# A change to a kernel

A Trainium2 kernel in raw Bass. Each change is traced through the code before it is run; then its result is given, and at the end why.

## The inputs

From the reference program:

~~~python
kernel_name = 'mk_early_fusion_d1_tok_img256_r4_aef951'
~~~

The reference program's inputs, by name, type and shape:

~~~text
x: float32 [4, 64, 56, 56]
txt: float32 [4, 77, 64]
L0_tok_W1: float32 [576, 64]
L0_tok_b1: float32 [64]
L0_tok_W2: float32 [64, 576]
L0_tok_b2: float32 [576]
L0_tok_W3: float32 [576, 64]
L0_tok_b3: float32 [64]
L0_attn_W_Q: float32 [64, 64]
L0_attn_W_V: float32 [64, 64]
L0_attn_W_O: float32 [64, 64]
L0_ffn_gate_w: float32 [64, 8]
L0_ffn_gate_b: float32 [8]
L0_ffn_W1: float32 [8, 64, 128]
L0_ffn_b1: float32 [8, 128]
L0_ffn_W2: float32 [8, 128, 64]
L0_ffn_b2: float32 [8, 64]
~~~

## The kernel

This version passes the check below. Parts that the changes do not touch are left out, as marked.

~~~python
from contextlib import ExitStack
import numpy as np
import concourse.bass as bass
from concourse import mybir
ALU = mybir.AluOpType
ACT = mybir.ActivationFunctionType
AX = mybir.AxisListType
F32 = mybir.dt.float32
F32R = mybir.dt.float32r
B, C, HW, TXT = 4, 64, 56, 77
PW = HW + 2
SEQ = HW * HW + TXT
TP = 2 * HW
UR = 8
UN = UR * HW
UT = UN // TP
UPI = HW // UR
UNITS = B * UPI
TI = UPI * UT
TT = TI + 1
NT = B * TT
NU = NT // UT
XA_IMG = 3424
XH_IMG = 3368
STEP = UR * PW
CHUNKS = 5
E, HID = 8, 128
LEVELS = 3
EPS_LN, EPS_L2, EPS_VAR = 1e-5, 1e-8, 1e-6
SCALE = 1.0 / 8.0
PSTEPS = UNITS
def haar_rows():
    cols = []
    for j in range(LEVELS):
        bc = 2 ** j
# ... lines 36 to 45 left out
STARTS, HAAR = haar_rows()
NSEG = len(STARTS)
NF = NSEG - 1
NV = NF + 1
NSUM = TT + NF
def rho_schedule():
    low, out = 1e-9, []
    while low < 1 - 1e-7:
        r = 2 / (1 + low)
        out.append(r)
        low = 1 - (1 - r * low) ** 2
    return out + [1.0] * (PSTEPS - len(out))
SMALL = {}
TABLE = {}
# ... lines 60 to 64 left out
NSMALL = _at
# ... lines 66 to 71 left out
NTABLE = _at
WORK = 5008 + NTABLE
def make_tables():
    f = np.float32
    small = np.zeros((128, NSMALL), f)
    def put(arr, spans, name, value):
        a, b = spans[name]
        value = np.asarray(value, f).reshape(len(value), -1)
        arr[:value.shape[0], a:b] = value
# ... lines 81 to 83 left out
    put(small, SMALL, "rho", np.tile(np.array(rho_schedule())[None], (128, 1)))
    put(small, SMALL, "basis", HAAR @ HAAR.T)
    put(small, SMALL, "ones", np.ones((128, C)))
    put(small, SMALL, "rank", np.tile(np.arange(E, 0, -1)[None], (128, 1)))
# ... lines 88 to 122 left out
def is_zero(m):
    return isinstance(m, int) and m == 0
def build(nc, pair, txt, tok_w1, tok_b1, tok_w2, tok_b2, tok_w3, tok_b3, wq, wq_t, wv, wo_t,
          gate_w, gate_b, ffn_w1, ffn_b1, ffn_w2, ffn_b2, small, table, seg_rows, out):
    ctx = ExitStack()
    with ctx:
        def sb(name, cols, dt=F32):
            return ctx.enter_context(nc.sbuf_tensor(name, [128, cols], dt))
        def sem(name):
            return ctx.enter_context(nc.semaphore(name))
        h = sb("h", NT * C)
        vx = sb("vx", 2 * NT * C)
        stack = sb("stack", 4 * XH_IMG + UN, F32R)
        work = sb("work", WORK)
        wts = sb("wts", 3584, F32R)
        w3_sb = sb("w3_sb", CHUNKS * C)
# ... lines 139 to 144 left out
        ps = ctx.enter_context(nc.psum_tensor("ps", [128, 8, 512], F32))
        def sm(name, rows=128):
            a, b = SMALL[name]
            return small_sb[0:rows, a:b]
        tb0 = WORK - NTABLE
        def tab(name, rows=TP):
            a, b = TABLE[name]
            return work[0:rows, tb0 + a:tb0 + b]
        def grid(ap, inner):
            return ap.rearrange("p (t c) -> p t c", c=inner)
        ident = sm("ident")
        b1_sb = bias[:, 0:1]
        b2_sb = bias[:, 1:1 + CHUNKS]
        eb1_sb = bias[:, 6:6 + E]
        b3_sb = bias[0:TP, 14:14 + C]
        gb_sb = bias[0:TP, 78:78 + E]
        pin = work[:, tb0:tb0 + 9 * C]
        xa = vx[:, 0:B * XA_IMG]
        xh = stack[:, 0:B * XH_IMG]
        hl = stack[:, B * XH_IMG:B * XH_IMG + UN]
        gates = work[:, 0:CHUNKS * UN]
        gated = work[:, CHUNKS * UN:2 * CHUNKS * UN]
        w1_raw = work[:, 0:9 * 128]
        w2_raw = work[:, 9 * 128:14 * 128]
        w1h, w1l = wts[:, 0:1152], wts[:, 1152:2304]
        w2h, w2l = wts[:, 2304:2944], wts[:, 2944:3584]
        qkvh, qkvl = wts[:, 0:256], wts[:, 256:512]
        gwhl = wts[:, 2048:2048 + 2 * E]
# ... lines 173 to 204 left out
        NR = TT * B * NV
# ... lines 206 to 234 left out
        prob, pick, keep, cand, last_p = (vx[0:TP, g0 + i * 928:g0 + (i + 1) * 928] for i in range(5))
        cw = vx[0:TP, g0 + 5 * 928:g0 + 6 * 928]
        cw_t = vx[:, 0:8 * TP]
        gtop, gsum = stat[0:TP, 0:NT], stat[0:TP, NT:2 * NT]
        act_g = [vx[:, 1024 + i * UN:1024 + (i + 1) * UN] for i in range(4)]
        wy = vx[0:TP, 3072:3072 + 2048]
        wsum = vx[0:TP, 5120:5376]
        carry_rows = nc.dram_tensor("carry_rows", [B, TT, C], F32, kind="Internal").ap()
        names = """d_small d_tokw d_img0 d_img1 d_img2 d_img3 d_txt d_pin d_table d_segr d_rows d_carry d_ffnw d_ffn2 d_out
        z_text w_split x_hi x_up x_lo h1_ps h1_relu h1_step hl_ready s_ps s_sig u_ready o_ps o_out
        p_init p_chain x_ready p_ps r_ready xn_ps w_ps w_hi w_ready
        ln1 ln1_root ln2 ln2_root ln_bn
        q_cen q_xn q_hi q_lo q_tps q_t q_ps q_sb q_sq q_qk q_dots q_root q_small q_invs q_segw q_cos q_sin q_rot
        q_rsum q_vsum q_racc q_vacc
        f_ps f_sb f_dve f_far f_carry f_vhi f_vsb f_exp f_pow f_dhi f_dw
        y_dwr y_dps y_dwt y_ps y_far y_self y_self2 y_sum y_h y_bn y_out y_bnc
        g_cen g_xn g_hi g_lo g_tps g_t g_ps g_gate g_logit g_w g_whi g_ew g_dve g_exp g_cwps g_cwt g_bps g_bias
        e_h e_g e_y e_used e_red e_out""".split()
        s = {n: sem(n) for n in names}
        block = ctx.enter_context(nc.Block())
        d_img = [s["d_img0"], s["d_img1"], s["d_img2"], s["d_img3"]]
        def tiles(buf, start, n, inner=C):
            return grid(buf[:, bass.ds(start * inner, n * inner)], inner)
        def window(buf, lo, hi, off):
            return buf[lo:hi, bass.ds(off, STEP)].rearrange("p (r w) -> p r w", w=PW)[:, :, 0:HW]
        def tile_major(buf, width):
            return buf.rearrange("p (t c) -> p t c", c=width)
        def spread(ap, n):
            return ap.unsqueeze(2).to_broadcast([ap.shape[0], ap.shape[1], n])
        def rope_table(name, r, text):
            if text:
                return tab(name)[:, TI * 32:TT * 32].unsqueeze(1).unsqueeze(1).to_broadcast([TP, UT, 4, 32])
            return tab(name)[:, bass.ds(r * 32, UT * 32)].rearrange("p (t d) -> p t d", d=32).unsqueeze(2)\
                .to_broadcast([TP, UT, 4, 32])
        def rows_of(buf, j, text, inner=C):
            if text:
                return grid(buf[0:TP, B * TI * inner:NT * inner], inner)
            return buf[0:TP, 0:B * TI * inner].rearrange("p (b t c) -> p b t c", b=B, c=inner)[:, :, bass.ds(j, 1), :]\
                .rearrange("p b o c -> p b (o c)")
        @block.sync
        def _(sp):
            sp.dma_start(small_sb[:, :], small).then_inc(s["d_small"], 16)
            sp.dma_start(w1_raw, tok_w1).then_inc(s["d_tokw"], 16)
            sp.dma_start(w2_raw, tok_w2).then_inc(s["d_tokw"], 16)
            sp.dma_start(xa[:, 0:XA_IMG], pair[0]).then_inc(s["d_img0"], 16)
            sp.dma_start(b1_sb, tok_b1).then_inc(s["d_tokw"], 16)
            sp.dma_start(b2_sb, tok_b2).then_inc(s["d_tokw"], 16)
            sp.dma_start(w3_sb[:, :], tok_w3).then_inc(s["d_tokw"], 16)
            sp.dma_start(b3_sb, tok_b3).then_inc(s["d_tokw"], 16)
            sp.dma_start(eb1_sb, ffn_b1).then_inc(s["d_tokw"], 16)
            sp.dma_start(gb_sb, gate_b).then_inc(s["d_tokw"], 16)
            sp.dma_start(a_in, wq).then_inc(s["d_pin"], 16)
            sp.dma_start(a_tt, wq_t).then_inc(s["d_pin"], 16)
            sp.dma_start(wv_sb, wv).then_inc(s["d_pin"], 16)
            sp.dma_start(wo_sb, wo_t).then_inc(s["d_pin"], 16)
            for b in range(1, B):
                sp.dma_start(xa[:, b * XA_IMG:(b + 1) * XA_IMG], pair[b]).then_inc(d_img[b], 16)
            sp.wait_ge(s["z_text"], 1)
            for b in range(B):
                k = B * TI + b
                sp.dma_start(h[0:TXT, k * C:(k + 1) * C], txt[b]).then_inc(s["d_txt"], 16)
            sp.wait_ge(s["o_ps"], UNITS)
            sp.wait_ge(s["w_ps"], 1)
            sp.dma_start(work[:, tb0:tb0 + NTABLE], table).then_inc(s["d_table"], 16)
            sp.wait_ge(s["q_xn"], NU)
            sp.dma_start(segr, seg_rows).then_inc(s["d_segr"], 16)
            sp.wait_ge(s["f_carry"], 1)
            sp.dma_start(carry_rows.rearrange("b t c -> t b c"), carry.rearrange("t (b c) -> t b c", c=C))\
              .then_inc(s["d_rows"], 16)
            sp.wait_ge(s["d_rows"], 16)
            crow = vals[TP:TP + 1, :]
            sp.dma_start(crow[:, 0:B * TI * C].rearrange("o (b k) -> o b k", b=B),
                         carry_rows[:, 0:TI, :].rearrange("(o b) t c -> o b (t c)", o=1)).then_inc(s["d_carry"], 16)
            sp.dma_start(crow[:, B * TI * C:NT * C].rearrange("o (b c) -> o b c", b=B),
                         carry_rows[:, TI:TT, :].rearrange("(o b) t c -> o b (t c)", o=1)).then_inc(s["d_carry"], 16)
            sp.wait_ge(s["y_out"], TT)
            sp.wait_ge(s["y_bnc"], TT)
            sp.dma_start(gw_raw, gate_w).then_inc(s["d_ffnw"], 16)
            sp.dma_start(ew1_raw, ffn_w1).then_inc(s["d_ffnw"], 16)
            sp.dma_start(ew2_sb, ffn_w2).then_inc(s["d_ffn2"], 16)
            sp.dma_start(eb2_blk, ffn_b2).then_inc(s["d_ffn2"], 16)
            out_rows = out.rearrange("b s c -> (b s) c")
            with sp.Fori(0, UNITS) as m:
                sp.wait_ge(s["e_out"], m + 1)
                b = m // UPI
                dst = out_rows[bass.ds(m * UN + b * TXT, UN), :].rearrange("(t p) c -> p t c", p=TP)
                sp.dma_start(dst, tiles(h[0:TP, :], m * UT, UT)).then_inc(s["d_out"], 16)
            sp.wait_ge(s["e_out"], NU)
            for b in range(B):
                k = B * TI + b
                sp.dma_start(out[b, HW * HW:SEQ, :], h[0:TXT, k * C:(k + 1) * C]).then_inc(s["d_out"], 16)
            sp.wait_ge(s["d_out"], 16 * (UNITS + B))
        def wait(eng, name, value):
            if not (isinstance(value, int) and value <= 0):
                eng.wait_ge(s[name], value)
        def pipeline(eng, body, units, lead, lag):
            first = lag + 3 + (lag + 3) % 2
            pairs = (units - lead - first) // 2
            end = first + 2 * pairs
            for i in range(-lead, first):
                body(i, i % 2, lambda u: 0 <= u < units)
            with eng.Fori(first // 2, end // 2) as j:
                body(2 * j, 0, lambda u: True)
                body(2 * j + 1, 1, lambda u: True)
            for i in range(end, units + lag):
                body(i, i % 2, lambda u: 0 <= u < units)
        def tile_stats(eng, k):
            return eng.bn_stats(bn[:, bass.ds(k * 6, 6)], h[0:TP, bass.ds(k * C, C)])
        def norm_stats(eng, name, step0):
            count = [step0]
            def then(ins):
                count[0] += 1
                ins.then_inc(s[name], 1)
                eng.wait_ge(s[name], count[0])
# ... lines 349 to 354 left out
            then(eng.scalar_tensor_tensor(out=vare, in0=rstd, scalar=C / 4.0, in1=vare, op0=ALU.mult, op1=ALU.add))
            eng.tensor_scalar(vare, vare, 1.0 / C, EPS_LN, ALU.mult, ALU.add).then_inc(s[name], 1)
            eng.wait_ge(s[name + "_root"], 1)
            count[0] += 1
# ... lines 359 to 364 left out
        def _(pe):
            def conv(off, last=False):
                n = 0
                for w in (w1h, w1l):
                    for tap in range(9):
                        mm = pe.matmul(ps[:, 0, 0:UN], w[:, tap * 128:(tap + 1) * 128],
                                       window(xh, 0, 128, off + (tap // 3) * PW + tap % 3),
                                       start=(n == 0), stop=(n == 17))
                        n += 1
                mm.then_inc(s["h1_ps"], 1)
            pe.wait_ge(s["w_split"], 4)
            pe.wait_ge(s["x_hi"], 1)
            pe.wait_ge(s["x_lo"], 1)
            conv(0)
            pe.wait_ge(s["d_pin"], 64)
            pe.wait_ge(s["d_small"], 16)
            pe.matmul(ps[0:C, 7, 0:C], a_t, a_t, start=True, stop=True).then_inc(s["p_init"], 1)
            pe.wait_ge(s["p_chain"], 1)
            pe.transpose(ps[0:1, 7, 64:128], rowsum, ident[0:C, 0:C]).then_inc(s["p_init"], 1)
            pe.wait_ge(s["p_chain"], 2)
            pe.matmul(ps[0:C, 7, 128:129], sm("ones", 1)[:, 0:C], rowmax[0:1, :], start=True, stop=True)\
              .then_inc(s["p_init"], 1)
            def unit(n, last):
                pe.wait_ge(s["hl_ready"], n + 1)
                for k in range(CHUNKS):
                    pe.matmul(ps[:, 1 + k, 0:UN], w2h[:, k * 128:(k + 1) * 128], hl, start=True, stop=False)
                    pe.matmul(ps[:, 1 + k, 0:UN], w2l[:, k * 128:(k + 1) * 128], hl, start=False, stop=True)\
                      .then_inc(s["s_ps"], 1)
                pe.wait_ge(s["x_ready"], n + 1)
                pe.matmul(ps[:, 7, 0:C], a_tt, xx, start=True, stop=True).then_inc(s["p_ps"], 1)
                if not last:
                    b = (n + 1) // UPI
                    pe.wait_ge(s["x_hi"], b + 1)
                    pe.wait_ge(s["x_lo"], b + 1)
                    conv((n + 1) * STEP + b * (XH_IMG - UPI * STEP))
                pe.wait_ge(s["r_ready"], n + 1)
                pe.matmul(ps[:, 7, 128:192], xtx, resid, start=True, stop=True)
                pe.matmul(ps[0:C, 7, 64:128], resid, xt, start=True, stop=True)\
                  .then_inc(s["xn_ps"], 1)
                pe.wait_ge(s["u_ready"], CHUNKS * n + CHUNKS)
                for t in range(UT):
                    for k in range(CHUNKS):
                        mm = pe.matmul(ps[0:TP, 6, t * C:(t + 1) * C],
                                       gated[:, k * UN + t * TP:k * UN + (t + 1) * TP],
                                       w3_sb[:, k * C:(k + 1) * C], start=(k == 0), stop=(k == CHUNKS - 1))
                mm.then_inc(s["o_ps"], 1)
            with pe.Fori(0, UNITS - 1) as n:
                unit(n, False)
            unit(UNITS - 1, True)
            pe.wait_ge(s["x_ready"], UNITS + 1)
            pe.matmul(ps[:, 0, 0:C], sm("dup_i", C), a_in, start=True, stop=True)
            pe.matmul(ps[:, 0, C:2 * C], sm("dup_i", C), xt, start=True, stop=True)
            pe.matmul(ps[:, 0, 2 * C:3 * C], wv_sb, wo_sb, start=True, stop=True)
            pe.matmul(ps[:, 0, 3 * C:4 * C], wv_sb, wo_sb, start=True, stop=True).then_inc(s["w_ps"], 1)
            def attention(i, p, live):
                q = 1 - p
                if live(i + 1):
                    m = i + 1
                    wait(pe, "q_t", m + 1)
                    if is_zero(m):
                        pe.wait_ge(s["w_ready"], 1)
                    wait(pe, "q_sb", m)
                    for t in range(UT):
                        for n, w in enumerate((qkvh, qkvl)):
                            mm = pe.matmul(ps[0:TP, 3 + t // 2, t % 2 * 256:t % 2 * 256 + 256],
                                           tok_t[q][:, t * TP:(t + 1) * TP], w, start=(n == 0), stop=(n == 1))
                    mm.then_inc(s["q_ps"], 1)
                if live(i - 2):
                    m = i - 2
                    text = isinstance(m, int) and m == NU - 1
                    wait(pe, "q_rot", m + 1)
                    wait(pe, "q_segw", m + 1)
                    wait(pe, "q_racc", m - 1)
                    for t in range(UT):
                        o = ps[:, 5 + 2 * p, t * 18:(t + 1) * 18] if text else ps[:, 5 + 2 * p, 0:18]
                        mm = pe.matmul(o, rot[p][:, t * 128:(t + 1) * 128], segw[p][:, t * 18:(t + 1) * 18],
                                       start=(text or t == 0), stop=(text or t == UT - 1))
                    mm.then_inc(s["q_rsum"], 1)
                if live(i + 2):
                    m = i + 2
                    wait(pe, "q_lo", m + 1)
                    wait(pe, "q_t", m - 1)
                    for t in range(UT):
                        mm = pe.transpose(ps[:, 1 + p, t * TP:(t + 1) * TP],
                                          tok_hl[p][:, t * 128:(t + 1) * 128].bitcast(F32), ident[0:TP, 0:TP])
                    mm.then_inc(s["q_tps"], 1)
                if live(i):
                    m = i
                    text = isinstance(m, int) and m == NU - 1
                    r = TI if text else m % UPI * UT
                    wait(pe, "q_sb", m + 1)
                    wait(pe, "q_vacc", m - 1)
                    for t in range(UT):
                        j = r if text else r + t
                        o = ps[0:C, 6 * p, t * NSUM:(t + 1) * NSUM] if text else ps[0:C, 6 * p, 0:NSUM]
                        mm = pe.matmul(o, qkv[p][:, t, 128:192], tab("sums")[:, bass.ds(j * NSUM, NSUM)],
                                       start=(text or t == 0), stop=(text or t == UT - 1))
                    mm.then_inc(s["q_vsum"], 1)
# ... lines 463 to 553 left out
            def hidden(m, e):
                pe.matmul(ps[:, e % 4, 0:UN], ew1h[:, e * HID:(e + 1) * HID], all_t[:, bass.ds(m * UN, UN)],
                          start=True, stop=False)
                pe.matmul(ps[:, e % 4, 0:UN], ew1l[:, e * HID:(e + 1) * HID], all_t[:, bass.ds(m * UN, UN)],
                          start=False, stop=True).then_inc(s["e_h"], 1)
# ... lines 559 to 574 left out
            hidden(0, 1)
            experts(0, True, False)
            with pe.Fori(1, NU - 1) as m:
                experts(m, False, False)
            experts(NU - 1, False, True)
        @block.scalar
        def _(act):
            def round_image(b):
                act.wait_ge(d_img[b], 16)
                act.activation(xh[0:C, b * XH_IMG:b * XH_IMG + PW * PW],
                               xa[0:C, b * XA_IMG + PW:b * XA_IMG + PW + PW * PW], ACT.Copy).then_inc(s["x_hi"], 1)
            def hidden_layer(n):
                act.wait_ge(s["h1_ps"], n + 1)
                act.activation(hid, ps[:, 0, 0:UN], ACT.Relu, bias=b1_sb).then_inc(s["h1_relu"], 1)
            def gates_of(n):
                for k in range(CHUNKS):
                    act.wait_ge(s["s_ps"], CHUNKS * n + k + 1)
                    act.activation(gates[:, k * UN:(k + 1) * UN], ps[:, 1 + k, 0:UN], ACT.Sigmoid,
                                   bias=b2_sb[:, k:k + 1]).then_inc(s["s_sig"], 1)
            act.wait_ge(s["d_small"], 16)
            act.activation(tiny, sm("two_i")[:, 0:1], ACT.Sigmoid)
            round_image(0)
            act.wait_ge(s["d_tokw"], 128)
            hidden_layer(0)
            for b in range(B):
                gates_of(b * UPI)
                hidden_layer(b * UPI + 1)
                if b + 1 < B:
                    round_image(b + 1)
# ... lines 604 to 609 left out
            def attention(i, p, live):
                q = 1 - p
                if live(i - 1):
                    wait(act, "q_dots", i)
                    wait(act, "q_invs", i - 2)
                    act.activation(root_u[q].rearrange("p (t c) -> p t c", c=2), dots_u[q][:, :, 0:2], ACT.Sqrt)\
                       .then_inc(s["q_root"], 1)
                if live(i + 1):
                    m = i + 1
                    wait(act, "q_tps", m + 1)
                    wait(act, "q_ps", m - 1)
                    act.activation(tok_t[q], ps[:, 1 + q, 0:UN], ACT.Copy).then_inc(s["q_t"], 1)
                if live(i):
                    wait(act, "q_sb", i + 1)
                    wait(act, "q_dots", i - 1)
                    act.activation(prod[p][:, :, 0:128], qkv[p][:, :, 0:128], ACT.Square).then_inc(s["q_sq"], 1)
                if live(i + 2):
                    m = i + 2
                    wait(act, "q_xn", m + 1)
                    wait(act, "q_tps", m - 1)
                    act.activation(tile_major(tok_hl[p], 128)[:, :, 0:C], tile_major(xn[p], C), ACT.Copy)\
                       .then_inc(s["q_hi"], 1)
                if live(i + 1):
                    m = i + 1
                    ps_u = ps[0:TP, 3:5, :].rearrange("p b (t c) -> p b t c", c=256)
                    wait(act, "q_ps", m + 1)
                    wait(act, "q_vsum", m - 1)
                    wait(act, "q_rot", m - 1)
                    act.activation(qkv[q].rearrange("p (b t) c -> p b t c", b=2), ps_u[:, :, :, 0:192], ACT.Copy)
                    act.activation(vals[0:TP, bass.ds(m * UT * C, UT * C)].rearrange("p (b t c) -> p b t c", b=2, c=C),
                                   ps_u[:, :, :, 128:192], ACT.Copy).then_inc(s["q_sb"], 1)
            pipeline(act, attention, NU, 2, 3)
            act.wait_ge(s["f_pow"], 1)
# ... lines 643 to 646 left out
            def attend(i, p, live):
                q = 1 - p
                if live(i + 1):
                    wait(act, "y_dps", i + 2)
                    wait(act, "y_ps", i)
                    act.activation(dwT[q], ps[:, q, 0:TP], ACT.Copy).then_inc(s["y_dwt"], 1)
                if live(i + 2):
                    wait(act, "y_dps", i + 1)
                    act.activation(grid(dwr[p], 64), dhl[:, bass.ds((i + 2) * 64, 64)].unsqueeze(1)
                                   .to_broadcast([TP, 2, 64]), ACT.Copy).then_inc(s["y_dwr"], 1)
                if live(i - 1):
                    m = i - 1
# ... lines 659 to 687 left out
            with act.Fori(0, NU) as m:
                for e in range(E):
                    act.wait_ge(s["e_h"], E * m + e + 1)
                    act.activation(act_g[e % 4], ps[:, e % 4, 0:UN], ACT.Gelu, bias=eb1_sb[:, e:e + 1])\
                       .then_inc(s["e_g"], 1)
        @block.gpsimd
        def _(pool):
            pool.memset(h[0:TP, B * TI * C:NT * C], 0.0).then_inc(s["z_text"], 1)
            pool.wait_ge(s["z_text"], 1)
            for b in range(1, B):
                pool.wait_ge(s["x_up"], b + 1)
                up = xh[C:128, b * XH_IMG:b * XH_IMG + PW * PW]
                pool.tensor_tensor(up, xa[C:128, b * XA_IMG:b * XA_IMG + PW * PW], up.bitcast(F32),
                                   ALU.subtract).then_inc(s["x_lo"], 1)
            pool.wait_ge(s["x_lo"], B)
            pool.wait_ge(s["d_table"], 16)
            def attention(i, p, live):
                if live(i):
                    text = isinstance(i, int) and i == NU - 1
                    wait(pool, "q_sb", i + 1)
                    wait(pool, "q_dots", i - 1)
                    pool.tensor_tensor(prod[p][:, :, 128:192], qkv[p][:, :, 0:64], qkv[p][:, :, 64:128], ALU.mult)\
                        .then_inc(s["q_qk"], 1)
                    wait(pool, "q_rot", i - 1)
                    pool.tensor_tensor(mcos[p], qkv[p][:, :, 0:128].rearrange("p t (g d) -> p t g d", d=32),
                                       rope_table("cos", TI if text else i % UPI * UT, text), ALU.mult)\
                        .then_inc(s["q_cos"], 1)
                if live(i + 2):
                    wait(pool, "q_hi", i + 3)
                    t3 = tile_major(tok_hl[p], 128)
                    pool.tensor_tensor(t3[:, :, C:128], tile_major(xn[p], C), t3[:, :, 0:C].bitcast(F32),
                                       ALU.subtract).then_inc(s["q_lo"], 1)
            pipeline(pool, attention, NU, 2, 3)
            pool.wait_ge(s["f_dw"], 1)
            def attend(i, p, live):
                if live(i):
                    text = isinstance(i, int) and i == TI
                    wait(pool, "y_h", i - 1)
                    pool.tensor_tensor(grid(self_part[p], C), rows_of(vals, i, text),
                                       spread(wdiag[:, bass.ds(i * B, B)], C), ALU.mult).then_inc(s["y_self"], 1)
                    wait(pool, "y_self", i + 1)
                    pool.tensor_tensor(grid(self_part[p], C), grid(self_part[p], C), rows_of(h, i, text), ALU.add)\
                        .then_inc(s["y_self2"], 1)
            pipeline(pool, attend, TT, 2, 2)
            def route(i, p, live):
                if live(i + 2):
                    wait(pool, "g_hi", i + 3)
                    t3 = tile_major(hl2[p], 128)
                    pool.tensor_tensor(t3[:, :, C:128], tile_major(xn[p], C), t3[:, :, 0:C], ALU.subtract)\
                        .then_inc(s["g_lo"], 1)
            pipeline(pool, route, NU, 2, 2)
        @block.vector
        def _(dve):
            dve.wait_ge(s["d_tokw"], 128)
            for n, (hi, lo, raw) in enumerate(((w1h, w1l, w1_raw), (w2h, w2l, w2_raw))):
                dve.tensor_copy(hi, raw).then_inc(s["w_split"], 1)
                dve.wait_ge(s["w_split"], 2 * n + 1)
                dve.tensor_tensor(lo, raw, hi.bitcast(F32), ALU.subtract).then_inc(s["w_split"], 1)
            def split_image(b):
                dve.wait_ge(d_img[b], 16)
                up = xh[C:128, b * XH_IMG:b * XH_IMG + PW * PW]
                src = xa[C:128, b * XA_IMG:b * XA_IMG + PW * PW]
                dve.tensor_copy(up, src).then_inc(s["x_up"], 1)
                if b == 0:
                    dve.wait_ge(s["x_up"], 1)
                    dve.tensor_tensor(up, src, up.bitcast(F32), ALU.subtract).then_inc(s["x_lo"], 1)
            split_image(0)
            def split_hidden(n):
                dve.wait_ge(s["h1_relu"], n + 1)
                dve.tensor_copy(hl, hid).then_inc(s["h1_step"], 1)
                dve.wait_ge(s["h1_step"], n + 1)
                dve.tensor_tensor(hl[C:128, :], hid[C:128, :], hl[C:128, :].bitcast(F32), ALU.subtract)\
                   .then_inc(s["hl_ready"], 1)
            split_hidden(0)
            dve.wait_ge(s["p_init"], 1)
# ... lines 763 to 766 left out
            dve.wait_ge(s["p_init"], 3)
            dve.tensor_scalar(bound, ps[0:C, 7, 128:129], 1e-30, None, ALU.max).then_inc(s["p_chain"], 1)
            dve.wait_ge(s["p_chain"], 3)
            dve.reciprocal(bound_inv, bound).then_inc(s["p_chain"], 1)
            dve.wait_ge(s["p_chain"], 4)
            dve.tensor_scalar(xx, a_t, bound_inv, None, ALU.mult)
            dve.tensor_scalar(xt, a_in, bound_inv, None, ALU.mult).then_inc(s["x_ready"], 1)
            def tokenizer(n, last):
                off = n * STEP + (n // UPI) * (XA_IMG - UPI * STEP)
                for k in range(CHUNKS):
                    dve.wait_ge(s["s_sig"], CHUNKS * n + k + 1)
                    g3 = gates[:, k * UN:(k + 1) * UN].rearrange("p (r w) -> p r w", w=HW)
                    u3 = gated[:, k * UN:(k + 1) * UN].rearrange("p (r w) -> p r w", w=HW)
                    if k < 3:
                        dve.tensor_tensor(u3, g3, window(xa, 0, 128, off + PW + k), ALU.mult)\
                           .then_inc(s["u_ready"], 1)
                    elif k == 3:
                        dve.tensor_tensor(u3[0:C], g3[0:C], window(xa, 0, C, off + 3 * PW), ALU.mult)
                        dve.tensor_tensor(u3[C:128], g3[C:128], window(xa, C, 128, off + 2 * PW + 1), ALU.mult)\
                           .then_inc(s["u_ready"], 1)
                    else:
                        dve.tensor_tensor(u3, g3, window(xa, 0, 128, off + 3 * PW + 2), ALU.mult)\
                           .then_inc(s["u_ready"], 1)
                    if k == 1:
                        dve.wait_ge(s["p_ps"], n + 1)
                        dve.tensor_scalar(resid, ps[0:C, 7, 0:C], sm("rho", C)[:, bass.ds(n, 1)], None, ALU.mult)\
                           .then_inc(s["p_chain"], 1)
                        dve.wait_ge(s["p_chain"], n + 5)
                        dve.tensor_tensor(resid, sm("two_i", C), resid, ALU.subtract).then_inc(s["r_ready"], 1)
                if not last:
                    split_hidden(n + 1)
                dve.wait_ge(s["xn_ps"], n + 1)
                dve.tensor_scalar(xtx, ps[0:C, 7, 64:192], sm("rho", C)[:, bass.ds(n, 1)], None, ALU.mult)\
                   .then_inc(s["x_ready"], 1)
                wait(dve, "o_out", n)
                dve.wait_ge(s["o_ps"], n + 1)
                dve.tensor_tensor(tiles(h[0:TP, :], n * UT, UT), grid(ps[0:TP, 6, 0:UT * C], C),
                                  b3_sb.unsqueeze(1).to_broadcast([TP, UT, C]), ALU.add).then_inc(s["o_out"], 1)
            def stats_of(n):
                for t in range(UT):
                    tile_stats(dve, n * UT + t)
            for b in range(B):
                tokenizer(b * UPI, False)
                if b:
                    stats_of(b * UPI - 1)
                if b + 1 < B:
                    split_image(b + 1)
                with dve.Fori(b * UPI + 1, (b + 1) * UPI - (b == B - 1)) as n:
                    tokenizer(n, False)
                    stats_of(n - 1)
            tokenizer(UNITS - 1, True)
            stats_of(UNITS - 2)
            dve.wait_ge(s["w_ps"], 1)
            dve.tensor_copy(qkvh, ps[:, 0, 0:256]).then_inc(s["w_hi"], 1)
            dve.wait_ge(s["w_hi"], 1)
            dve.tensor_tensor(qkvl, ps[:, 0, 0:256], qkvh.bitcast(F32), ALU.subtract).then_inc(s["w_ready"], 1)
            dve.wait_ge(s["o_out"], UNITS)
            dve.wait_ge(s["d_txt"], 64)
            stats_of(UNITS - 1)
            for b in range(B - 1):
                tile_stats(dve, B * TI + b)
            tile_stats(dve, NT - 1).then_inc(s["ln_bn"], 1)
            dve.wait_ge(s["ln_bn"], 1)
            norm_stats(dve, "ln1", 0)
            dve.wait_ge(s["d_table"], 16)
            def centre(m, p, step, taken):
                wait(dve, taken, m - 1)
                dve.tensor_tensor(grid(xn[p], C), tiles(h[0:TP, :], m * UT, UT), spread(mean[:, bass.ds(m * UT, UT)], C),
                                  ALU.subtract).then_inc(s[step], 1)
            def scale(m, p, step, ready):
                wait(dve, step, m + 1)
                dve.tensor_tensor(grid(xn[p], C), grid(xn[p], C), spread(rstd[:, bass.ds(m * UT, UT)], C),
                                  ALU.mult).then_inc(s[ready], 1)
            def attention(i, p, live):
# ... lines 841 to 884 left out
                if live(i):
                    wait(dve, "q_sq", i + 1)
                    wait(dve, "q_qk", i + 1)
                    dve.tensor_reduce(dots_u[p], prod[p].rearrange("p t (g c) -> p t g c", c=C), AX.X,
                                      ALU.add).then_inc(s["q_dots"], 1)
                refine(2)
                ro = rot[p].rearrange("p (t q g d) -> p t q g d", q=2, g=2, d=32)
# ... lines 892 to 903 left out
                if live(i - 1):
# ... lines 905 to 916 left out
                    dve.tensor_tensor(segw[q].rearrange("p (t q g) -> p t q g", q=2, g=NSEG), ind,
                                      inv_u[q].rearrange("p (t c) -> p t c", c=2).unsqueeze(3)
                                      .to_broadcast([TP, UT, 2, NSEG]), ALU.mult).then_inc(s["q_segw"], 1)
                    dve.tensor_copy(inv[:, bass.ds(m * UT * 2, UT * 2)], inv_u[q]).then_inc(s["q_invs"], 1)
            dve.memset(seg_q[:, :], 0.0)
            dve.memset(seg_v[:, :], 0.0).then_inc(s["f_dve"], 1)
# ... lines 923 to 932 left out
            for n, (dst, src) in enumerate(((ks0, ps[0:C, 0, 0:72]), (qk9, ps[0:NSEG, 1, 0:B * NSEG]),
                                            (bq9, ps[0:NSEG, 2, 0:B * NSEG]))):
                dve.wait_ge(s["f_ps"], n + 1)
                dve.tensor_copy(dst, src).then_inc(s["f_sb"], 1)
            dve.wait_ge(s["f_ps"], 4)
            dve.tensor_scalar(far9, ps[0:NSEG, 0, 0:B * NF], SCALE, None, ALU.mult).then_inc(s["f_sb"], 1)
# ... lines 939 to 946 left out
            def then(ins):
                step[0] += 1
                ins.then_inc(s["f_dve"], 1)
                dve.wait_ge(s["f_dve"], step[0])
# ... lines 951 to 962 left out
            def rows(ap):
                return ap.rearrange("p (t b j) -> p t b j", b=B, j=NV)
            def flat(ap):
                return ap.rearrange("p (n j) -> p n j", j=NV)
            def per_pos(name, width):
                return tab(name).rearrange("p (t j) -> p t j", j=width).unsqueeze(2).to_broadcast([TP, TT, B, width])
            def per_row(ap):
                return ap.unsqueeze(2).to_broadcast([TP, NT, NV])
            def by_pos(ap):
                return ap.rearrange("p (t b) -> p t b", b=B)
# ... lines 973 to 992 left out
            then(dve.tensor_reduce(mean1, flat(dev), AX.X, ALU.max))
            dve.tensor_tensor(flat(dev), flat(dev), per_row(mean1), ALU.subtract).then_inc(s["f_exp"], 1)
            dve.wait_ge(s["f_exp"], 2)
            then(dve.tensor_tensor(rows(sqv), rows(ex), per_pos("count", NV), ALU.mult))
# ... lines 997 to 1005 left out
            then(dve.tensor_tensor(d4, d4, per_pos("before", NF), ALU.mult))
            d32, hl3 = dwt.rearrange("p (t c) -> p t c", c=32), dhl.rearrange("p (t c) -> p t c", c=64)
            dve.tensor_copy(hl3[:, :, 0:32].bitcast(F32R), d32).then_inc(s["f_dhi"], 1)
            dve.wait_ge(s["f_dhi"], 1)
            dve.tensor_tensor(hl3[:, :, 32:64], d32, hl3[:, :, 0:32], ALU.subtract).then_inc(s["f_dw"], 1)
            def attend(i, p, live):
                q = 1 - p
                def stats(half):
                    if live(i - 1):
                        if half == 0:
                            wait(dve, "y_h", i)
                            wait(dve, "y_bnc", i - 2)
                        for b in (2 * half, 2 * half + 1):
                            ins = dve.bn_stats(bn_u[q][:, b * 6:(b + 1) * 6], new_h[q][:, b * C:(b + 1) * C])
                        if half == 1:
                            ins.then_inc(s["y_bn"], 1)
                if live(i):
                    wait(dve, "y_ps", i + 1)
                    dve.tensor_tensor(grid(far_part[p], C), grid(ps[0:TP, 2 + p, 0:256], C),
                                      spread(wown[:, bass.ds(i * B, B)], C), ALU.mult).then_inc(s["y_far"], 1)
                stats(0)
                if live(i):
                    wait(dve, "y_far", i + 1)
                    dve.tensor_tensor(far_part[p], far_part[p], ps[0:TP, 4 + p, 0:256], ALU.add).then_inc(s["y_sum"], 1)
                stats(1)
                if live(i):
                    wait(dve, "y_sum", i + 1)
                    wait(dve, "y_self2", i + 1)
                    wait(dve, "y_out", i - 1)
                    dve.tensor_tensor(new_h[p], far_part[p], self_part[p], ALU.add).then_inc(s["y_h"], 1)
            pipeline(dve, attend, TT, 2, 2)
            dve.wait_ge(s["y_out"], TT)
# ... lines 1038 to 1064 left out
            def then2(ins):
                gstep[0] += 1
                ins.then_inc(s["g_dve"], 1)
                dve.wait_ge(s["g_dve"], gstep[0])
            def g3(ap):
                return grid(ap, E)
            def each(ap):
                return spread(ap, E)
# ... lines 1073 to 1117 left out
_INS = ["pair", "txt", "tok_w1", "tok_b1", "tok_w2", "tok_b2", "tok_w3", "tok_b3", "wq", "wq_t", "wv", "wo_t",
        "gate_w", "gate_b", "ffn_w1", "ffn_b1", "ffn_w2", "ffn_b2", "small", "table", "seg_rows"]
def kernel(**inputs):
# ... lines 1121 to 1157 left out
    data = {
        "pair": pair, "txt": inputs["txt"], "tok_w1": w1, "tok_b1": _np.concatenate([b1, b1])[:, None],
        "tok_w2": w2, "tok_b2": b2.reshape(128, CHUNKS), "tok_w3": w3.reshape(128, CHUNKS * C),
        "tok_b3": _np.tile(_np.asarray(inputs["L0_tok_b3"])[None], (TP, 1)),
        "wq": inputs["L0_attn_W_Q"], "wq_t": _np.concatenate([_np.asarray(inputs["L0_attn_W_Q"]).T] * 2, 1),
        "wv": _np.concatenate([wv, wv], 1), "wo_t": _np.asarray(inputs["L0_attn_W_O"]).T,
        "gate_w": _np.concatenate([gw, gw], 0), "gate_b": _np.tile(_np.asarray(inputs["L0_ffn_gate_b"])[None], (TP, 1)),
# ... lines 1165 to 1170 left out
    for name in _INS:
        a = _np.ascontiguousarray(data[name])
        arrays[f"in_{name}_dram"] = a
        args.append(nc.dram_tensor(f"in_{name}_dram", a.shape, _mybir.dt.from_np(a.dtype), kind="ExternalInput").ap())
    args.append(nc.dram_tensor("out_0_dram", (B, SEQ, C), _mybir.dt.from_np(_np.dtype("float32")),
# ... lines 1176 to 1180 left out
~~~

## The check

Each version is built for the chip and then run in the instruction-level simulator with its race detector on. The run must end, and the outputs must be finite and agree with the reference within bounds. A version can fail by a data race, a semaphore race, a deadlock, NaN or inf, wrong values, a read of memory that it has not written, or a refusal by the build. The simulator fills memory that was never written with NaN and refuses most reads of bytes that still belong to an earlier tile.

## Change 1, to the kernel above

~~~diff
--- before.py
+++ after.py
@@ -23,6 +23,8 @@
 XA_IMG = 3424
 XH_IMG = 3368
 STEP = UR * PW
+PIECES = 5
+PIECE = 673
 CHUNKS = 5
 E, HID = 8, 128
 LEVELS = 3
@@ -160,7 +162,12 @@
         gb_sb = bias[0:TP, 78:78 + E]
         pin = work[:, tb0:tb0 + 9 * C]
         xa = vx[:, 0:B * XA_IMG]
-        xh = stack[:, 0:B * XH_IMG]
+        xh = stack[:, 0:2 * XH_IMG]
+        ghi = stack[:, 2 * XH_IMG:2 * XH_IMG + CHUNKS * UN]
+        glo = stack[:, 2 * XH_IMG + CHUNKS * UN:2 * XH_IMG + 2 * CHUNKS * UN]
+        w3_at = 2 * XH_IMG + 2 * CHUNKS * UN
+        w3hl = stack[:, w3_at:w3_at + CHUNKS * 128].rearrange("p (k c) -> p k c", c=128)
+        assert PW * PW <= PIECES * PIECE <= XH_IMG
         hl = stack[:, B * XH_IMG:B * XH_IMG + UN]
         gates = work[:, 0:CHUNKS * UN]
         gated = work[:, CHUNKS * UN:2 * CHUNKS * UN]
@@ -241,7 +248,7 @@
         wsum = vx[0:TP, 5120:5376]
         carry_rows = nc.dram_tensor("carry_rows", [B, TT, C], F32, kind="Internal").ap()
         names = """d_small d_tokw d_img0 d_img1 d_img2 d_img3 d_txt d_pin d_table d_segr d_rows d_carry d_ffnw d_ffn2 d_out
-        z_text w_split x_hi x_up x_lo h1_ps h1_relu h1_step hl_ready s_ps s_sig u_ready o_ps o_out
+        z_text w_split x_hi x_up x_lo h1_ps h1_relu h1_step hl_ready s_ps s_sig u_ready u_hi u_lo_even u_lo_odd o_ps o_out
         p_init p_chain x_ready p_ps r_ready xn_ps w_ps w_hi w_ready
         ln1 ln1_root ln2 ln2_root ln_bn
         q_cen q_xn q_hi q_lo q_tps q_t q_ps q_sb q_sq q_qk q_dots q_root q_small q_invs q_segw q_cos q_sin q_rot
@@ -372,7 +379,7 @@
                                        start=(n == 0), stop=(n == 17))
                         n += 1
                 mm.then_inc(s["h1_ps"], 1)
-            pe.wait_ge(s["w_split"], 4)
+            pe.wait_ge(s["w_split"], 6)
             pe.wait_ge(s["x_hi"], 1)
             pe.wait_ge(s["x_lo"], 1)
             conv(0)
@@ -395,18 +402,23 @@
                 if not last:
                     b = (n + 1) // UPI
                     pe.wait_ge(s["x_hi"], b + 1)
-                    pe.wait_ge(s["x_lo"], b + 1)
-                    conv((n + 1) * STEP + b * (XH_IMG - UPI * STEP))
+                    pe.wait_ge(s["x_lo"], b * PIECES + 1)
+                    conv((n + 1) % UPI * STEP + b % 2 * XH_IMG)
                 pe.wait_ge(s["r_ready"], n + 1)
                 pe.matmul(ps[:, 7, 128:192], xtx, resid, start=True, stop=True)
                 pe.matmul(ps[0:C, 7, 64:128], resid, xt, start=True, stop=True)\
                   .then_inc(s["xn_ps"], 1)
-                pe.wait_ge(s["u_ready"], CHUNKS * n + CHUNKS)
-                for t in range(UT):
-                    for k in range(CHUNKS):
-                        mm = pe.matmul(ps[0:TP, 6, t * C:(t + 1) * C],
-                                       gated[:, k * UN + t * TP:k * UN + (t + 1) * TP],
-                                       w3_sb[:, k * C:(k + 1) * C], start=(k == 0), stop=(k == CHUNKS - 1))
+                for k in range(CHUNKS):
+                    if k % 2 == 0:
+                        pe.wait_ge(s["u_lo_even"], 3 * n + k // 2 + 1)
+                    else:
+                        pe.wait_ge(s["u_lo_odd"], 2 * n + k // 2 + 1)
+                    for t in range(UT):
+                        for part in (ghi, glo):
+                            mm = pe.matmul(ps[0:TP, 6, t * 128:(t + 1) * 128],
+                                           part[:, k * UN + t * TP:k * UN + (t + 1) * TP], w3hl[:, k],
+                                           start=(k == 0 and t == 0 and part is ghi),
+                                           stop=(k == CHUNKS - 1 and t == UT - 1 and part is glo))
                 mm.then_inc(s["o_ps"], 1)
             with pe.Fori(0, UNITS - 1) as n:
                 unit(n, False)
@@ -581,16 +593,23 @@
         def _(act):
             def round_image(b):
                 act.wait_ge(d_img[b], 16)
-                act.activation(xh[0:C, b * XH_IMG:b * XH_IMG + PW * PW],
+                act.activation(xh[0:C, b % 2 * XH_IMG:b % 2 * XH_IMG + PW * PW],
                                xa[0:C, b * XA_IMG + PW:b * XA_IMG + PW + PW * PW], ACT.Copy).then_inc(s["x_hi"], 1)
             def hidden_layer(n):
                 act.wait_ge(s["h1_ps"], n + 1)
                 act.activation(hid, ps[:, 0, 0:UN], ACT.Relu, bias=b1_sb).then_inc(s["h1_relu"], 1)
             def gates_of(n):
+                def hi(k):
+                    act.wait_ge(s["u_ready"], CHUNKS * n + k + 1)
+                    act.activation(ghi[:, k * UN:(k + 1) * UN], gated[:, k * UN:(k + 1) * UN], ACT.Copy)\
+                       .then_inc(s["u_hi"], 1)
                 for k in range(CHUNKS):
                     act.wait_ge(s["s_ps"], CHUNKS * n + k + 1)
                     act.activation(gates[:, k * UN:(k + 1) * UN], ps[:, 1 + k, 0:UN], ACT.Sigmoid,
                                    bias=b2_sb[:, k:k + 1]).then_inc(s["s_sig"], 1)
+                    if k:
+                        hi(k - 1)
+                hi(CHUNKS - 1)
             act.wait_ge(s["d_small"], 16)
             act.activation(tiny, sm("two_i")[:, 0:1], ACT.Sigmoid)
             round_image(0)
@@ -694,12 +713,25 @@
         def _(pool):
             pool.memset(h[0:TP, B * TI * C:NT * C], 0.0).then_inc(s["z_text"], 1)
             pool.wait_ge(s["z_text"], 1)
-            for b in range(1, B):
-                pool.wait_ge(s["x_up"], b + 1)
-                up = xh[C:128, b * XH_IMG:b * XH_IMG + PW * PW]
-                pool.tensor_tensor(up, xa[C:128, b * XA_IMG:b * XA_IMG + PW * PW], up.bitcast(F32),
-                                   ALU.subtract).then_inc(s["x_lo"], 1)
-            pool.wait_ge(s["x_lo"], B)
+            def gated_lo(n):
+                for k in range(0, CHUNKS, 2):
+                    pool.wait_ge(s["u_hi"], CHUNKS * n + k + 1)
+                    c = slice(k * UN, (k + 1) * UN)
+                    pool.tensor_tensor(glo[:, c], gated[:, c], ghi[:, c].bitcast(F32), ALU.subtract)\
+                        .then_inc(s["u_lo_even"], 1)
+            for b in range(B):
+                gated_lo(b * UPI)
+                if b + 1 < B:
+                    pool.wait_ge(s["x_up"], b + 2)
+                    with pool.Fori(0, PIECES) as u:
+                        up = xh[C:128, bass.ds((b + 1) % 2 * XH_IMG + u * PIECE, PIECE)]
+                        pool.tensor_tensor(up, xa[C:128, bass.ds((b + 1) * XA_IMG + u * PIECE, PIECE)],
+                                           up.bitcast(F32), ALU.subtract).then_inc(s["x_lo"], 1)
+                        gated_lo(u + (b * UPI + 1))
+                    gated_lo(b * UPI + UPI - 1)
+                else:
+                    with pool.Fori(b * UPI + 1, UNITS) as n:
+                        gated_lo(n)
             pool.wait_ge(s["d_table"], 16)
             def attention(i, p, live):
                 if live(i):
@@ -743,10 +775,15 @@
                 dve.tensor_copy(hi, raw).then_inc(s["w_split"], 1)
                 dve.wait_ge(s["w_split"], 2 * n + 1)
                 dve.tensor_tensor(lo, raw, hi.bitcast(F32), ALU.subtract).then_inc(s["w_split"], 1)
+            w3_raw = w3_sb[:, :].rearrange("p (k c) -> p k c", c=C)
+            dve.tensor_copy(w3hl[:, :, 0:C], w3_raw).then_inc(s["w_split"], 1)
+            dve.wait_ge(s["w_split"], 5)
+            dve.tensor_tensor(w3hl[:, :, C:128], w3_raw, w3hl[:, :, 0:C].bitcast(F32), ALU.subtract)\
+               .then_inc(s["w_split"], 1)
             def split_image(b):
                 dve.wait_ge(d_img[b], 16)
-                up = xh[C:128, b * XH_IMG:b * XH_IMG + PW * PW]
-                src = xa[C:128, b * XA_IMG:b * XA_IMG + PW * PW]
+                up = xh[C:128, b % 2 * XH_IMG:b % 2 * XH_IMG + PIECES * PIECE]
+                src = xa[C:128, b * XA_IMG:b * XA_IMG + PIECES * PIECE]
                 dve.tensor_copy(up, src).then_inc(s["x_up"], 1)
                 if b == 0:
                     dve.wait_ge(s["x_up"], 1)
@@ -773,6 +810,11 @@
             dve.tensor_scalar(xt, a_in, bound_inv, None, ALU.mult).then_inc(s["x_ready"], 1)
             def tokenizer(n, last):
                 off = n * STEP + (n // UPI) * (XA_IMG - UPI * STEP)
+                def odd_lo(k):
+                    dve.wait_ge(s["u_hi"], CHUNKS * n + k + 1)
+                    c = slice(k * UN, (k + 1) * UN)
+                    dve.tensor_tensor(glo[:, c], gated[:, c], ghi[:, c].bitcast(F32), ALU.subtract)\
+                       .then_inc(s["u_lo_odd"], 1)
                 for k in range(CHUNKS):
                     dve.wait_ge(s["s_sig"], CHUNKS * n + k + 1)
                     g3 = gates[:, k * UN:(k + 1) * UN].rearrange("p (r w) -> p r w", w=HW)
@@ -793,15 +835,22 @@
                            .then_inc(s["p_chain"], 1)
                         dve.wait_ge(s["p_chain"], n + 5)
                         dve.tensor_tensor(resid, sm("two_i", C), resid, ALU.subtract).then_inc(s["r_ready"], 1)
+                    if k == 3:
+                        odd_lo(1)
+                odd_lo(3)
                 if not last:
                     split_hidden(n + 1)
                 dve.wait_ge(s["xn_ps"], n + 1)
                 dve.tensor_scalar(xtx, ps[0:C, 7, 64:192], sm("rho", C)[:, bass.ds(n, 1)], None, ALU.mult)\
                    .then_inc(s["x_ready"], 1)
-                wait(dve, "o_out", n)
+                wait(dve, "o_out", 2 * n)
                 dve.wait_ge(s["o_ps"], n + 1)
-                dve.tensor_tensor(tiles(h[0:TP, :], n * UT, UT), grid(ps[0:TP, 6, 0:UT * C], C),
-                                  b3_sb.unsqueeze(1).to_broadcast([TP, UT, C]), ALU.add).then_inc(s["o_out"], 1)
+                parts = grid(ps[0:TP, 6, :], 128)
+                hn = tiles(h[0:TP, :], n * UT, UT)
+                dve.tensor_tensor(hn, parts[:, :, 0:C], b3_sb.unsqueeze(1).to_broadcast([TP, UT, C]), ALU.add)\
+                   .then_inc(s["o_out"], 1)
+                dve.wait_ge(s["o_out"], 2 * n + 1)
+                dve.tensor_tensor(hn, hn, parts[:, :, C:128], ALU.add).then_inc(s["o_out"], 1)
             def stats_of(n):
                 for t in range(UT):
                     tile_stats(dve, n * UT + t)
@@ -820,7 +869,7 @@
             dve.tensor_copy(qkvh, ps[:, 0, 0:256]).then_inc(s["w_hi"], 1)
             dve.wait_ge(s["w_hi"], 1)
             dve.tensor_tensor(qkvl, ps[:, 0, 0:256], qkvh.bitcast(F32), ALU.subtract).then_inc(s["w_ready"], 1)
-            dve.wait_ge(s["o_out"], UNITS)
+            dve.wait_ge(s["o_out"], 2 * UNITS)
             dve.wait_ge(s["d_txt"], 64)
             stats_of(UNITS - 1)
             for b in range(B - 1):
~~~

### Trace

**Step 1. The hunks.**
- `PIECES = 5`, `PIECE = 673`.
- `stack`: `xh` becomes two image slots; new `ghi`, `glo`, `w3hl`.
- New semaphores `u_hi`, `u_lo_even`, `u_lo_odd`.
- PE: `w_split` wait 4 → 6; `x_lo` wait `b * PIECES + 1`; new `conv` offset; bank 6 matmuls read `ghi`/`glo` and `w3hl`, one `start`.
- ACT: `round_image` uses slot `b % 2`; `hi(k)` copies `gated` to `ghi`.
- Pool: `gated_lo` writes even chunks of `glo`; the image low half goes in five pieces; `pool.wait_ge(s["x_lo"], B)` is removed.
- DVE: splits `w3_sb`; `split_image` uses slot `b % 2`, 3365 columns; `odd_lo`; two adds into `h`; `o_out` counts double.

**Step 2. Layout.** UN = 448, UPI = 7, UT = 4, UNITS = 28, STEP = 464. `xh` is 0:6736, `ghi` 6736:8976, `glo` 8976:11216, `w3hl` 11216:11856, `hl` starts at 13472. No overlap. 3364 ≤ 3365 ≤ 3368, so the assert holds; 3365 ≤ `XA_IMG` 3424 keeps the source inside the loaded image. The largest `conv` window starts at 6·464 + 118 = 2902 and spans to 3366, inside a slot. Its last element read is 2902 + 7·58 + 55 = 3363, which is written in both halves. Later aliases of `stack` are defined in lines left out.

**Step 3. Bank 6 accumulation.** Four tiles of 128 columns fill 512 fp32, one bank. Only k = 0, t = 0, `ghi` has `start`. The Trainium skill, "PSUM — Partial Sum Buffer", states that such a matmul clears the written-bits of the whole bank on the quadrants it writes, and that a later matmul without the flag overwrites where the bit is clear. 112 partitions cover four quadrants. Tiles t = 1..3 use disjoint columns, so their first matmul overwrites. The sum (ghi + glo)·[w3hi | w3lo] plus the two DVE adds gives the full product.

**Step 4. Bank 6 reuse.** Is unit n+1's first matmul ordered after DVE's reads of unit n? It waits `u_lo_even` ≥ 3(n+1)+1 ← Pool waits `u_hi` ← ACT waits `u_ready` ≥ 5(n+1)+1 ← DVE's chunk 0 multiply of unit n+1, queued after both adds. The same page gives VectorE's queue as strict FIFO, and these are reads followed by a later completion increment. Closed.

**Step 5. Counts.** `w_split`: 4 + 2 = 6; DVE's wait of 5 names the copy. `u_hi`: 5 per unit from ACT alone. `u_lo_even`: 3 per unit; k = 4 waits 3n+3. `u_lo_odd`: 2 per unit; k = 3 waits 2n+2. Pool's units for b = 0 are 0, 1..5, 6; for b = 3 they are 21, 22..27; all 28 are covered. `o_out`: 2 per unit, final 56.

**Step 6. `x_lo`.** DVE gives 1; Pool gives 5 per image. PE waits 6, 11, 16 for b = 1, 2, 3, each the full image. Pool's first increment follows `x_up` ≥ 2, which DVE raises in `split_image(1)` after `tokenizer(0)`. That needs `s_ps`, which follows `conv(0)` and PE's wait `x_lo` ≥ 1. So value 1 can only be DVE's. Can PE stall? At n = 6 it needs piece u = 4, which follows `gated_lo(4)`; that needs only PE unit 4. No cycle.

**Step 7. Slot reuse in `xh`.** Image 2 overwrites slot 0. The last reader of image 0 is `conv` for unit 6, signalled as `h1_ps` = 7. ACT's `round_image(2)` follows `hidden_layer(8)`, which waits `h1_ps` ≥ 9. DVE's `split_image(2)` follows `tokenizer(7)`, whose `split_hidden(8)` waits `h1_relu` ≥ 9. Both are ordered, and image 3 repeats this seven units later. Pool's earlier writes to slot 1 were seen by PE at `x_lo` ≥ 6, upstream of the same chain.

**Step 8. Deadlock inside a unit.** ACT: sig0, sig1, hi0, sig2, hi1, sig3, hi2, sig4, hi3, hi4, then `hidden_layer(n+1)` in the printed trips (the rest of that loop is left out). DVE after chunk 1 waits `p_ps` ≥ n+1, which PE issues before `conv`. `odd_lo(1)` needs hi1 ← `u_ready` 5n+2, done. `odd_lo(3)` needs hi3 ← sig4 and `u_ready` 5n+4, done. `split_hidden(n+1)` needs `h1_ps` from `conv`, which precedes PE's `u_lo` waits. Every wait can be met.

**Step 9. Overwriting `ghi`/`glo` for unit n+1.** PE's reads end at `o_ps` = n+1. DVE waits on that before the chunk multiplies of unit n+1. ACT's `hi` follows `u_ready`, and Pool follows `u_hi`. DVE's `odd_lo` follows in its own queue. Closed.

**Step 10. Overwriting `gated`.** New readers are ACT, Pool and DVE. Pool's reads complete at `u_lo_even`, PE waits on all of them, then `o_ps`, then DVE. ACT's hi(k) precedes each low-part step through `u_hi`. The write-to-read order `gated` → Pool runs `u_ready` → ACT → `u_hi`. Both directions hold.

**Step 11. `gates` and banks 1–5.** ACT's sigmoid of unit n+1 overwrites `gates[k]`; hi(4) of unit n has already waited `u_ready` ≥ 5n+5. These orders are unchanged or tighter.

**Step 12. `stats_of(n - 1)` against the second add.** Which wait orders the `bn_stats` read of unit n−1's tiles after DVE's write? The Trainium skill, "VectorE: DVE Perf Modes", warns that a same-engine read after write needs a semaphore. `tokenizer(n)` waits `o_out` ≥ 2n, the second add of unit n−1, before `stats_of(n - 1)`. The in-place add waits 2n+1, and `stats_of(UNITS - 1)` waits 56. All covered.

**Step 13. `w3hl` and the removed Pool wait.** `w3_sb` arrives under `d_tokw` ≥ 128; PE reads `w3hl` after `w_split` ≥ 6. Without `x_lo` ≥ B, Pool next waits `d_table`, which follows `o_ps` ≥ 28; PE waited `x_lo` ≥ 16 earlier, so Pool's writes are still ordered. Pool's pieces are disjoint columns.

**Step 14. Legality.** Pool touches SBUF only, both inputs starting at the same partition. `ghi`, `glo` and `w3hl` are float32r, written by ACT, DVE or Pool, and both matmul operands share that type. The stationary operand is 128×112, the moving one 128×128. The pieces have an odd length, 673, at 4-byte elements, so alignment holds. `(n + 1) % UPI` and `b % 2` are loop-register expressions; on limits for these the Trainium skill does not say.

**Step 15. Weighing.** No fault follows from the printed lines. The riskiest new accesses are the single-`start` bank 6 group, closed by the disjoint `t * 128` columns, and the `ghi`/`glo` rewrite, closed by `dve.wait_ge(s["o_ps"], n + 1)`. Remaining doubt lies in the register expressions and the unprinted aliases. The forecast is a pass.

Verdict before the run: it passes the check (chance of passing: 77 in 100).

### Result

The version failed with a data race.

~~~text
RaceCondition: Serialization hazard (Pool instruction with Q7 core 0 reading SBUF partitions 64-79 then Pool instruction with Q7 core 4 reading SBUF partitions 64-79): the earlier instruction is Pool instruction #10 and engine Pool is only synchronized with Pool instructions through #9 when the current instruction issues; two Q7 cores both reading, or both writing, the same 16 SBUF partitions at the same time can corrupt data and hang the Pool engine (seen on trn2 hardware). Make the Pool engine wait for the earlier instruction's completion before it issues the current one.
Earlier instruction:
I-2217 :  PL TensorTensor out=[dt.float32r@stack_set:R[Pool_tmp_2230][[13920, 64], [1, 673]]] in=[dt.float32@vx_set:R[Pool_tmp_2224][[14848, 64], [1, 673]], dt.float32@stack_set:R[Pool_tmp_2230][[13920, 64], [1, 673]]] op=AluOpType.subtract  update:S[x_lo]++1
Current instruction:
I-2239 :  PL TensorTensor wait:S[u_hi]>=R[Pool_tmp_2236] out=[dt.float32r@stack_set+8976:[[13920, 128], [1, 448]]] in=[dt.float32@work_set+2240:[[9354, 128], [1, 448]], dt.float32@stack_set+6736:[[13920, 128], [1, 448]]] op=AluOpType.subtract  update:S[u_lo_even]++1
~~~

## Trying a fix

The message pairs two Pool instructions on `stack` partitions 64-79. The earlier, I-2217, is an image piece of 673 columns on `xh[C:128]`; cores count from start partition 64, so core 0 serves 64-79. The current, I-2239, is `gated_lo` chunk 0 (448 columns at 8976) from partition 0, where core 4 serves them. Its `u_hi` wait does not depend on the piece. The change set this off by placing `gated_lo(u + (b * UPI + 1))` directly behind the piece.

The reverse slip follows: from u = 1, each piece comes behind the previous trip's `gated_lo` without a completion wait. A repair must order both switches. Before piece u, b * UPI + 1 + u units have raised `u_lo_even` three times each; after it, `x_lo` is DVE's 1 plus b * PIECES + u + 1.

~~~diff
--- before.py
+++ after.py
@@ -725,7 +725,9 @@
                     pool.wait_ge(s["x_up"], b + 2)
                     with pool.Fori(0, PIECES) as u:
+                        pool.wait_ge(s["u_lo_even"], 3 * (u + (b * UPI + 1)))
                         up = xh[C:128, bass.ds((b + 1) % 2 * XH_IMG + u * PIECE, PIECE)]
                         pool.tensor_tensor(up, xa[C:128, bass.ds((b + 1) * XA_IMG + u * PIECE, PIECE)],
                                            up.bitcast(F32), ALU.subtract).then_inc(s["x_lo"], 1)
+                        pool.wait_ge(s["x_lo"], u + (b * PIECES + 2))
                         gated_lo(u + (b * UPI + 1))
                     gated_lo(b * UPI + UPI - 1)
~~~

Both waits name completions of Pool instructions already issued, so neither can close a cycle. For b = 0 they are `u_lo_even` 3, 6, 9, 12, 15 and `x_lo` 2 to 6; DVE's `x_lo` increment precedes them through `x_up`. Outside the piece loop, no return to a start at partition 64 lacks a wait. The remaining risk is a second fault hidden by the first, in the bank 6 group or in unprinted aliases of `stack`; a pass is the likelier outcome. Chance of passing: 84 in 100.

The patched version passed the check.

The run confirms that the two waits clear the check; the patched version was not run on a chip. They cure the fault, keep the change whole, and give up overlap between Q7 cores at the switches of start partition that had no wait for completion. Neither wait was tested alone. At u = 0 the `u_lo_even` wait repeats an order: `x_up` follows `tokenizer(b * UPI)`, whose `o_ps` wait already implies that count. From u = 1 it is needed.

## Why change 1 failed

The deciding rule comes from the message: two Q7 cores must not both read, or both write, the same 16 partitions at once, even where they share no bytes. Before the change, `z_text` after the memset and `pool.wait_ge(s["x_lo"], B)` after the last image separated Pool instructions that start at partitions 0 and 64. The message reports corruption and hangs on trn2; a chip was not run.

The trace in hindsight. No step compared the start partitions of neighbouring Pool instructions. Step 6 placed piece u = 4 after `gated_lo(4)` only to look for a cycle. Step 13 closed with "Pool's pieces are disjoint columns" and read the removed `pool.wait_ge(s["x_lo"], B)` only as an order for data, as if separate bytes needed no wait. Step 14 checked one instruction's inputs, "both inputs starting at the same partition", and went no further.

The printed loop showed both `xh[C:128, ...]` and a `gated_lo` on all 128 partitions, with only a `u_hi` wait between them. The counts of steps 5 and 6, on which the patched version's waits build, hold on recount. Step 15's "No fault follows from the printed lines" is false, and it named other accesses as the riskiest, so its forecast of a pass was wrong.

To carry over. When a change interleaves Pool instructions that start at different partitions and overlap in range (here `C:128` and `0:128`), check that each is ordered after the completion of every earlier one in which another Q7 core reads, or writes, the same 16 partitions as it does, in both directions, even where the bytes are disjoint. A removed wait of Pool on its own semaphore may have been that separator.
